# A change to a kernel

A Trainium2 kernel in raw Bass. Each change is traced through the code before it is run; then its result is given, and at the end why.

## The inputs

From the reference program:

~~~python
kernel_name = 'mk_xattn_ffn_d4_seqx_r8_e48c22'
~~~

The reference program's inputs, by name, type and shape:

~~~text
x: float32 [128, 64, 128]
ctx_1024: float32 [128, 64, 128]
mask_Bx1xSxS2_ff0: float32 [128, 1, 64, 64]
mask_SxS2_bk1: bool [64, 64]
L0_xattn_w_q: float32 [128, 128]
L0_xattn_w_k: float32 [128, 128]
L0_xattn_w_v: float32 [128, 128]
L0_xattn_w_o: float32 [128, 128]
L0_ffn_W: float32 [128, 128]
L0_ffn_Wp: float32 [32, 128]
L0_ffn_bp: float32 [32]
L0_ffn_sim: float32 [32, 4]
L0_ffn_temp: float32 [1]
L0_ffn_Wd0: float32 [1, 128]
L0_ffn_Wu0: float32 [128, 1]
L0_ffn_Wd1: float32 [2, 128]
L0_ffn_Wu1: float32 [128, 2]
L0_ffn_Wd2: float32 [4, 128]
L0_ffn_Wu2: float32 [128, 4]
L0_ffn_Wd3: float32 [8, 128]
L0_ffn_Wu3: float32 [128, 8]
L1_xattn_Wq: float32 [128, 128]
L1_xattn_Wk: float32 [128, 128]
L1_xattn_Wv: float32 [128, 128]
L1_xattn_bv: float32 [128]
L1_xattn_Wo: float32 [128, 128]
L1_xattn_bo: float32 [128]
L1_ffn_gate_w: float32 [16, 128]
L1_ffn_w1: float32 [16, 128, 64]
L1_ffn_w3: float32 [16, 128, 64]
L1_ffn_w2: float32 [16, 64, 128]
L2_xattn_wo_w: float32 [128, 128]
L2_xattn_wo_b: float32 [128]
L2_ffn_W_r: float32 [128, 128]
L2_ffn_W_k: float32 [128, 128]
L2_ffn_W_v: float32 [128, 128]
L2_ffn_mu_r: float32 [128]
L2_ffn_mu_k: float32 [128]
L3_xattn_Wq: float32 [128, 128]
L3_xattn_bq: float32 [128]
L3_xattn_Wk: float32 [128, 128]
L3_xattn_bk: float32 [128]
L3_xattn_Wv: float32 [128, 128]
L3_xattn_bv: float32 [128]
L3_xattn_Wo: float32 [128, 128]
L3_xattn_bo: float32 [128]
L3_ffn_wqkv: float32 [2, 128, 1536]
L3_ffn_q_scale: float32 [2, 64]
L3_ffn_k_scale: float32 [2, 64]
L3_ffn_wo: float32 [2, 512, 128]
L3_ffn_ln_g: float32 [2, 128]
L3_ffn_ln_b: float32 [2, 128]
L3_ffn_w1: float32 [2, 128, 682]
L3_ffn_b1: float32 [2, 682]
L3_ffn_w2: float32 [2, 341, 128]
L3_ffn_b2: float32 [2, 128]
~~~

## The kernel

This version passes the check below. Parts that the changes do not touch are left out, as marked.

~~~python
from contextlib import ExitStack
import numpy as np
import concourse.bass as bass
from concourse import mybir
F32 = mybir.dt.float32
ACT = mybir.ActivationFunctionType
ALU = mybir.AluOpType
AX = mybir.AxisListType.X
P = 128
S = 64
NSEQ = 128
TILES = NSEQ * S // P
GT = 4
GROUPS = TILES // GT
GTOK = GT * P
GSEQ = GTOK // S
HEADS = 16
HD = P // HEADS
PAIRS = HEADS // 2
VC = HD + 1
LN_EPS = 1e-5
PROJ, RANKS = 32, (1, 2, 4, 8)
NLR, RSUM = len(RANKS), sum(RANKS)
ROUTE = PROJ + NLR + RSUM
LOG_SCALE = 20
EXPERTS, INTER, TOPK = 16, 64, 4
EC = EXPERTS * INTER // P
LHEADS, LD, LPAIRS = 8, 64, 4
INNER = LHEADS * LD
HALF = LD // 2
DEPTH = 2
HID = 341
# ... lines 33 to 42 stand in the diff
    def at(self, g, k):
        return g * self.per + (self.base + k)
def build_program(nc, w, x_in, ctx_t, mask_l2, mask_l3, out):
    with ExitStack() as ctx:
        def sb(name, shape, dt=F32):
            return ctx.enter_context(nc.sbuf_tensor(name, shape, dt))
# ... lines 49 to 55 stand in the diff
            for s in signals.values():
                s.closes(groups)
        x = sb("x", [P, TILES, P])
        ident = sb("ident", [P, P])
        ones = sb("ones", [P, P])
        attn_w = {n: sb("w_" + n, [P, P]) for n in (
            "L0_q", "L0_k", "L0_v", "L0_o", "L1_q", "L1_k", "L1_v", "L1_o", "L2_o",
            "L3_q", "L3_k", "L3_v", "L3_o")}
        row_bias = {n: sb("b_" + n, [P, P]) for n in ("L1_v", "L1_o", "L2_o", "L3_v", "L3_o")}
        col_bias = {n: sb("b_" + n, [P, 1]) for n in ("L3_q", "L3_k")}
        mask_l1_sb = sb("mask_l1_sb", [P, S])
        mask_l3_sb = sb("mask_l3_sb", [P, S])
        mask_l3_in = sb("mask_l3_in", [P, S], mybir.dt.uint8)
        xi = [sb(f"xi{i}", [P, GT, P]) for i in range(2)]
        ci = [sb(f"ci{i}", [P, GSEQ, 2, S]) for i in range(2)]
        kblk = [sb(f"kblk{i}", [P, HEADS, GTOK]) for i in range(2)]
        q_t = [sb(f"q_t{i}", [P, GTOK]) for i in range(2)]
        k_t = sb("k_t", [P, GTOK])
        v2 = [sb(f"v2{i}", [P, GSEQ, PAIRS, 2, VC]) for i in range(2)]
        x_norm = sb("x_norm", [P, GT, P])
        x_norm_t = sb("x_norm_t", [P, GTOK])
        bn = sb("bn", [P, GT, 6])
        mean = sb("mean", [P, GT])
        mean_gap = sb("mean_gap", [P, GT])
        dev = sb("dev", [P, GT])
        var_eps = sb("var_eps", [P, GT])
        var_log = sb("var_log", [P, GT])
        r0 = sb("r0", [P, GT])
        r_sq = sb("r_sq", [P, GT])
        rstd = sb("rstd", [P, GT])
        probs = [sb(f"probs{i}", [P, HEADS, S]) for i in range(2)]
        row_max = [sb(f"row_max{i}", [P, HEADS]) for i in range(2)]
# ... lines 88 to 126 left out
        ps_scores = [ctx.enter_context(nc.psum_tensor(f"ps_s{i}", [P, 2, 512], F32)) for i in range(2)]
        ps_pt = [ctx.enter_context(nc.psum_tensor(f"ps_pt{i}", [P, 512], F32)) for i in range(2)]
        ps_o = ctx.enter_context(nc.psum_tensor("ps_o", [P, 512], F32))
        ps_pj = ctx.enter_context(nc.psum_tensor("ps_pj", [P, 512], F32))
# ... lines 131 to 147 left out
                      (b_up1[l][:, :], w["b_up1"][l]), (w_dn[l][:, :, :], w["dn"][l]),
                      (b_dn[l][0:1, :], w["b_dn"][l]), (ln_gb[l][:, :], w["ln"][l])]
        with nc.Block() as block:
            @block.sync
            def _(sp):
                sp.wait_ge(zeroed.sem, 8 + DEPTH)
                for dst, src in loads:
                    sp.dma_start(dst, src).then_inc(loaded.sem, 16)
                sp.wait_ge(loaded.sem, 16 * len(loads))
            @block.vector
            def _(dve):
                for n in row_bias:
                    dve.memset(row_bias[n][:, :], 0.0).then_inc(zeroed.sem, 1)
                dve.memset(ones[:, :], 1.0).then_inc(zeroed.sem, 1)
                dve.memset(w_up[:, :], 0.0).then_inc(zeroed.sem, 1)
                dve.memset(gates[:, :, :], 0.0).then_inc(zeroed.sem, 1)
                for l in range(DEPTH):
                    dve.memset(b_dn[l][:, :], 0.0).then_inc(zeroed.sem, 1)
                for i in range(2):
                    dve.memset(kblk[i][:, :, :], 0.0).then_inc(zeroed.sem, 1)
                    dve.memset(v2[i][:, :, :, :, :], 0.0).then_inc(zeroed.sem, 1)
                dve.wait_ge(zeroed.sem, 12 + DEPTH)
                for i in range(2):
                    for j in range(2):
                        dve.memset(v2[i][j * S:(j + 1) * S, :, :, j, HD:VC], 1.0).then_inc(marked.sem, 1)
                dve.wait_ge(loaded.sem, 16 * len(loads))
                dve.tensor_scalar(mask_l3_sb[:, :], mask_l3_in[:, :], -NEG, NEG, ALU.mult, ALU.add)\
                   .then_inc(marked.sem, 1)
            @block.gpsimd
            def _(pool):
                pool.memset(ident[:, :], 0.0).then_inc(drawn.sem, 1)
                pool.wait_ge(drawn.sem, 1)
                pool.affine_select(out=ident[:, :], in_=ident[:, :], compare_op=ALU.not_equal, fill=1.0,
                                   base=0, pattern=[[-1, P]], channel_multiplier=1).then_inc(drawn.sem, 1)
                pool.wait_ge(drawn.sem, 2)
                pool.memset(mask_l1_sb[:, :], 0.0).then_inc(drawn.sem, 1)
                for b in range(2):
                    rows = mask_l1_sb[b * S:(b + 1) * S, :]
                    pool.wait_ge(drawn.sem, 3 + 2 * b)
                    pool.affine_select(out=rows, in_=rows, compare_op=ALU.is_gt, fill=NEG,
                                       base=0, pattern=[[-1, S]], channel_multiplier=1)\
                        .then_inc(drawn.sem, 1)
                    pool.wait_ge(drawn.sem, 4 + 2 * b)
                    pool.memset(rows[0:1, 0:1], 0.0).then_inc(drawn.sem, 1)
                pool.wait_ge(drawn.sem, 7)
                pool.memset(causal[:, :], 0.0).then_inc(drawn.sem, 1)
                for b in range(2):
                    rows = causal[b * S:(b + 1) * S, :]
                    pool.wait_ge(drawn.sem, 8 + b)
                    pool.affine_select(out=rows, in_=rows, compare_op=ALU.is_ge, fill=NEG,
                                       base=0, pattern=[[-1, S]], channel_multiplier=1)\
                        .then_inc(drawn.sem, 1)
                pool.wait_ge(drawn.sem, 10)
                pool.memset(pick_expert[:, :, :], 0.0).then_inc(drawn.sem, 1)
                pool.wait_ge(drawn.sem, 11)
                picks = pick_expert[:, :, :].rearrange("p c (j i) -> p c j i", j=2)
                pool.affine_select(out=picks, in_=picks, compare_op=ALU.not_equal, fill=1.0, base=0,
                                   pattern=[[-2, EC], [-1, 2], [0, INTER]], channel_multiplier=1)\
                    .then_inc(drawn.sem, 1)
        sp_turn = signal("sp_turn")
        dve_turn = signal("dve_turn")
        x_loaded = signal("x_loaded")
        stored = signal("stored")
        bn_done = signal("bn_done")
        var_ready = signal("var_ready")
        ln_ready = signal("ln_ready")
        r0_ready = signal("r0_ready")
        newton = signal("newton")
        x_norm_ready = signal("x_norm_ready")
        xt_in_psum = signal("xt_in_psum")
        xt_ready = signal("xt_ready")
        added = signal("added")
        def open_front(added_per, norm=True):
            for s, per in ((x_loaded, 16), (stored, 16), (xt_in_psum, 1), (xt_ready, 1), (added, added_per)):
                s.opens(per)
            if norm:
                for s, per in ((bn_done, GT + 6), (var_ready, 1), (ln_ready, 1), (r0_ready, 1), (newton, 4),
                               (x_norm_ready, GT)):
                    s.opens(per)
        def norm_stats(dve, g, par, src=xi):
            dve.wait_ge(x_loaded.sem, x_loaded.at(g, 16))
            for u in range(GT):
                dve.bn_stats(bn[:, u, :], src[par][:, u, :]).then_inc(bn_done.sem, 1)
            dve.wait_ge(bn_done.sem, bn_done.at(g, GT))
            dve.tensor_tensor(mean[:, :], bn[:, :, 1], bn[:, :, 4], ALU.add).then_inc(bn_done.sem, 1)
            dve.tensor_tensor(mean_gap[:, :], bn[:, :, 1], bn[:, :, 4], ALU.subtract)\
               .then_inc(bn_done.sem, 1)
            dve.tensor_tensor(dev[:, :], bn[:, :, 2], bn[:, :, 5], ALU.add).then_inc(bn_done.sem, 1)
            dve.wait_ge(bn_done.sem, bn_done.at(g, GT + 3))
            dve.tensor_scalar(mean[:, :], mean[:, :], 0.5, None, ALU.mult).then_inc(bn_done.sem, 1)
            dve.tensor_tensor(mean_gap[:, :], mean_gap[:, :], mean_gap[:, :], ALU.mult)\
               .then_inc(bn_done.sem, 1)
            dve.tensor_scalar(dev[:, :], dev[:, :], 1.0 / P, LN_EPS, ALU.mult, ALU.add)\
               .then_inc(bn_done.sem, 1)
            dve.wait_ge(bn_done.sem, bn_done.at(g, GT + 6))
            dve.scalar_tensor_tensor(out=var_eps[:, :], in0=mean_gap[:, :], scalar=0.25,
                                     in1=dev[:, :], op0=ALU.mult, op1=ALU.add)\
               .then_inc(var_ready.sem, 1)
        def normalise(dve, g, par, src=xi):
            dve.wait_ge(r0_ready.sem, r0_ready.at(g, 1))
            dve.tensor_tensor(r_sq[:, :], r0[:, :], r0[:, :], ALU.mult).then_inc(newton.sem, 1)
            dve.wait_ge(newton.sem, newton.at(g, 1))
            dve.tensor_tensor(r_sq[:, :], r_sq[:, :], var_eps[:, :], ALU.mult).then_inc(newton.sem, 1)
            dve.wait_ge(newton.sem, newton.at(g, 2))
            dve.tensor_scalar(r_sq[:, :], r_sq[:, :], -0.5, 1.5, ALU.mult, ALU.add)\
               .then_inc(newton.sem, 1)
            dve.wait_ge(newton.sem, newton.at(g, 3))
            dve.tensor_tensor(rstd[:, :], r0[:, :], r_sq[:, :], ALU.mult).then_inc(newton.sem, 1)
            dve.wait_ge(newton.sem, newton.at(g, 4))
            dve.wait_ge(xt_in_psum.sem, xt_in_psum.at(g, 0))
            for u in range(GT):
                dve.tensor_scalar(x_norm[:, u, :], src[par][:, u, :], mean[:, u:u + 1],
                                  rstd[:, u:u + 1], ALU.subtract, ALU.mult)\
                   .then_inc(x_norm_ready.sem, 1)
        def root(act, g):
            act.wait_ge(var_ready.sem, var_ready.at(g, 1))
            act.activation(var_log[:, :], var_eps[:, :], ACT.Ln).then_inc(ln_ready.sem, 1)
            act.wait_ge(ln_ready.sem, ln_ready.at(g, 1))
            act.wait_ge(newton.sem, newton.at(g, 0))
            act.activation(r0[:, :], var_log[:, :], ACT.Exp, scale=-0.5).then_inc(r0_ready.sem, 1)
        def transpose_x(pe, g):
            pe.wait_ge(x_norm_ready.sem, x_norm_ready.at(g, GT))
            for u in range(GT):
                last = pe.transpose(ps_pj[:, u * P:(u + 1) * P], x_norm[:, u, :], ident[:, :])
            last.then_inc(xt_in_psum.sem, 1)
        def cross_attention(name, scale, mask=None, mask_per_seq=None, project=True, relu=False):
# ... lines 274 to 278 left out
            c_loaded = signal("c_loaded", 32)
            m_loaded = signal("m_loaded", 16 if mask_per_seq is not None else 0)
            k_placed = signal("k_placed", 16 * HEADS)
            k_in_psum = signal("k_in_psum", 1 if project else 0)
            kt_ready = signal("kt_ready", 1 if project else 0)
            v_in_psum = signal("v_in_psum", 2)
            v_even = signal("v_even", 2)
            v_odd = signal("v_odd", 2)
            q_in_psum = signal("q_in_psum", 1 if project else 0)
            qt_ready = signal("qt_ready", 1 if project else 0)
            scored = signal("scored", GT)
            max_ready = signal("max_ready", GT)
            mask_added = signal("mask_added", GT if masked else 0)
            shifted = signal("shifted", GT)
            exp_ready = signal("exp_ready", GT)
            turned = signal("turned", 2 * GT, 2)
            pt_low = signal("pt_low", GT)
            pt_high = signal("pt_high", GT)
            summed = signal("summed", GT)
            rec_ready = signal("rec_ready", 2 * GT)
            o_ready = signal("o_ready", 2 * GT)
            ot_in_psum = signal("ot_in_psum", GT)
            ot_ready = signal("ot_ready", GT)
            y_ready = signal("y_ready", GT)
            q_src = q_t
            q_signal = qt_ready if project else xt_ready
            with nc.Block() as block:
                @block.sync
                def _(sp):
                    def load(g, par, wait_store):
                        if wait_store:
                            sp.wait_ge(stored.sem, stored.at(g - 1, 0))
                            sp.sem_inc(sp_turn.sem, 1)
                        sp.dma_start(xi[par][:, :, :], x[:, bass.ds(g * GT, GT), :]).then_inc(x_loaded.sem, 16)
                        if wait_store:
                            sp.wait_ge(v_in_psum.sem, v_in_psum.at(g - 1, 0))
                            sp.sem_inc(sp_turn.sem, 1)
                            if not project:
                                sp.wait_ge(k_placed.sem, k_placed.at(g - 1, 0))
                                sp.sem_inc(sp_turn.sem, 1)
                            if mask_per_seq is not None:
                                sp.wait_ge(mask_added.sem, mask_added.at(g - 1, 0))
                                sp.sem_inc(sp_turn.sem, 1)
                                sp.wait_ge(bn_done.sem, bn_done.at(g - 1, 1))
                            sp.sem_inc(sp_turn.sem, 1)
                        src = ctx_t[:, bass.ds(g * GTOK, GTOK)].rearrange("p (b k) -> p b k", k=S)
                        for j in range(2):
                            sp.dma_start(ci[par][:, :, j, :], src).then_inc(c_loaded.sem, 16)
                        if mask_per_seq is not None:
                            sp.dma_start(mask2[par][:, :, :], mask_per_seq[:, bass.ds(g * GT, GT), :])\
                              .then_inc(m_loaded.sem, 16)
                    def place_keys(g, par, wait_scores):
                        if project:
                            sp.wait_ge(kt_ready.sem, kt_ready.at(g, 1))
                        else:
                            sp.wait_ge(c_loaded.sem, c_loaded.at(g, 32))
                        sp.sem_inc(sp_turn.sem, 1)
                        if wait_scores:
                            sp.wait_ge(scored.sem, scored.at(g - 1, 1))
                        sp.sem_inc(sp_turn.sem, 1)
                        src = k_t[:, :] if project else ci[par][:, :, 0, :]
                        for h in range(HEADS):
# ... lines 341 to 344 left out
                            sp.dma_start(dst, src[rows]).then_inc(k_placed.sem, 16)
                    def body(g, par, ahead=True):
# ... lines 347 to 349 left out
                        sp.wait_ge(added.sem, added.at(g, GT))
                        sp.sem_inc(sp_turn.sem, 1)
                        sp.dma_start(x[:, bass.ds(g * GT, GT), :], xi[par][:, :, :]).then_inc(stored.sem, 16)
# ... lines 353 to 359 left out
                    sp.wait_ge(stored.sem, stored.at(GROUPS, 0))
                @block.vector
                def _(dve):
                    def values_even(g, par, wait_use):
                        if wait_use:
                            dve.wait_ge(summed.sem, summed.at(g - 1, 0))
                        for c in range(2):
                            dve.wait_ge(v_in_psum.sem, v_in_psum.at(g, c + 1))
                            src = ps_pj[0:S, :].rearrange("p (b r j d) -> p b r j d", b=4, r=PAIRS, j=2)
                            dve.tensor_copy(v2[par][0:S, 4 * c:4 * c + 4, :, 0, 0:HD], src[:, :, :, 0, :])\
                               .then_inc(v_even.sem, 1)
                    def softmax(g, u, par):
                        s = u % 2
                        scores = ps_scores[s][:, :, :].rearrange("p a (h k) -> p (a h) k", k=S)
                        dve.wait_ge(scored.sem, scored.at(g, u + 1))
                        dve.wait_ge(turned.sem, turned.at(g, 2 * u))
                        if masked:
# ... lines 377 to 381 left out
                            dve.tensor_tensor(probs[s][:, :, :], scores, m, ALU.add).then_inc(mask_added.sem, 1)
                            scores = probs[s][:, :, :]
                            dve.wait_ge(mask_added.sem, mask_added.at(g, u + 1))
                        dve.tensor_reduce(row_max[s][:, :], scores, AX, ALU.max).then_inc(max_ready.sem, 1)
                        dve.wait_ge(max_ready.sem, max_ready.at(g, u + 1))
                        dve.tensor_tensor(probs[s][:, :, :], scores,
                                          row_max[s][:, :].unsqueeze(2).broadcast_to([P, HEADS, S]),
                                          ALU.subtract).then_inc(shifted.sem, 1)
                    def turn_high(g, u):
                        dve.wait_ge(turned.sem, turned.at(g, 2 + 2 * u + 2))
                        dve.wait_ge(summed.sem, summed.at(g, u))
                        dve.tensor_copy(probs_t[:, 4:8, :], ps_pt[1][:, :].rearrange("p (r t) -> p r t", r=4))\
                           .then_inc(pt_high.sem, 1)
                    def divide(g, u):
                        dve.wait_ge(summed.sem, summed.at(g, u + 1))
                        dve.wait_ge(ot_in_psum.sem, ot_in_psum.at(g, u))
                        acc = ps_o[:, 0:PAIRS * 2 * 2 * VC].rearrange("p (r b j c) -> p r b j c", b=2, j=2, c=VC)
                        for b in range(2):
                            rows = slice(b * S, (b + 1) * S)
                            dve.reciprocal(rec[rows, :, :], acc[rows, :, b, :, HD]).then_inc(rec_ready.sem, 1)
                        for b in range(2):
                            rows = slice(b * S, (b + 1) * S)
                            dve.wait_ge(rec_ready.sem, rec_ready.at(g, 2 * u + b + 1))
                            dve.tensor_tensor(o[rows, :, :].rearrange("p (r j) d -> p r j d", j=2),
                                              acc[rows, :, b, :, 0:HD],
                                              rec[rows, :, :].unsqueeze(3).broadcast_to([S, PAIRS, 2, HD]),
                                              ALU.mult).then_inc(o_ready.sem, 1)
                    def add_residual(g, u, par):
                        dve.wait_ge(y_ready.sem, y_ready.at(g, u + 1))
                        y = ps_pt[1][:, 0:P]
                        xu = xi[par][:, u, :]
                        if relu:
                            dve.scalar_tensor_tensor(out=xu, in0=y, scalar=0.0, in1=xu, op0=ALU.max,
                                                     op1=ALU.add).then_inc(added.sem, 1)
                        else:
                            dve.tensor_tensor(xu, y, xu, ALU.add).then_inc(added.sem, 1)
                    def body(g, par, ahead=True):
                        nxt, other = g + 1, 1 - par
                        if ahead:
                            if mask_per_seq is not None:
                                dve.wait_ge(m_loaded.sem, m_loaded.at(nxt, 16))
# ... lines 423 to 440 left out
                    if mask_per_seq is not None:
                        dve.wait_ge(m_loaded.sem, m_loaded.at(0, 16))
# ... lines 443 to 452 left out
                def _(act):
                    def keys(g):
                        if not project:
                            return
                        act.wait_ge(k_in_psum.sem, k_in_psum.at(g, 1))
                        act.wait_ge(k_placed.sem, k_placed.at(g, 0))
                        if bk is None:
                            act.activation(k_t[:, :], ps_pj[:, :], ACT.Copy).then_inc(kt_ready.sem, 1)
                        else:
                            act.activation(k_t[:, :], ps_pj[:, :], ACT.Identity, bias=bk[:, 0:1])\
                               .then_inc(kt_ready.sem, 1)
                    def values_odd(g, par, wait_use):
                        if wait_use:
                            act.wait_ge(summed.sem, summed.at(g - 1, 0))
                        for c in range(2):
                            act.wait_ge(v_in_psum.sem, v_in_psum.at(g, c + 1))
                            src = ps_pj[S:P, :].rearrange("p (b r j d) -> p b r j d", b=4, r=PAIRS, j=2)
                            act.activation(v2[par][S:P, 4 * c:4 * c + 4, :, 1, 0:HD], src[:, :, :, 1, :], ACT.Copy)\
                               .then_inc(v_odd.sem, 1)
                    def x_transposed(g, par, wait_use):
                        act.wait_ge(xt_in_psum.sem, xt_in_psum.at(g, 1))
                        if project:
                            act.wait_ge(q_in_psum.sem, q_in_psum.at(g, 0))
                            act.activation(x_norm_t[:, :], ps_pj[:, :], ACT.Copy).then_inc(xt_ready.sem, 1)
                        else:
                            if wait_use:
                                act.wait_ge(scored.sem, scored.at(g - 1, 0))
                            act.activation(q_t[par][:, :], ps_pj[:, :], ACT.Copy).then_inc(xt_ready.sem, 1)
                    def queries(g, par, wait_use):
                        if not project:
                            return
                        act.wait_ge(q_in_psum.sem, q_in_psum.at(g, 1))
                        if wait_use:
                            act.wait_ge(scored.sem, scored.at(g - 1, 0))
                        if bq is None:
                            act.activation(q_t[par][:, :], ps_pj[:, :], ACT.Copy).then_inc(qt_ready.sem, 1)
                        else:
                            act.activation(q_t[par][:, :], ps_pj[:, :], ACT.Identity, bias=bq[:, 0:1])\
                               .then_inc(qt_ready.sem, 1)
                    def exponentials(g, u):
                        act.wait_ge(shifted.sem, shifted.at(g, u + 1))
                        p = probs[u % 2][:, :, :]
                        act.activation(p, p, ACT.Exp, scale=scale).then_inc(exp_ready.sem, 1)
                    def turn_low(g, u):
                        act.wait_ge(turned.sem, turned.at(g, 2 + 2 * u + 1))
                        act.wait_ge(summed.sem, summed.at(g, u))
                        act.activation(probs_t[:, 0:4, :], ps_pt[0][:, :].rearrange("p (r t) -> p r t", r=4),
                                       ACT.Copy).then_inc(pt_low.sem, 1)
                    def o_transposed(g, u):
                        act.wait_ge(ot_in_psum.sem, ot_in_psum.at(g, u + 1))
                        act.wait_ge(y_ready.sem, y_ready.at(g, u))
                        act.activation(o_t[:, :], ps_pt[0][:, 0:P], ACT.Copy).then_inc(ot_ready.sem, 1)
# ... lines 505 to 542 left out
                def _(pe):
                    pe.sem_inc(turned.sem, 2)
                    def project_kv(g, par):
                        pe.wait_ge(c_loaded.sem, c_loaded.at(g, 32))
                        pe.wait_ge(q_signal.sem, q_signal.at(g, 0))
                        if project:
                            pe.matmul(ps_pj[:, :], wk[:, :], ci[par][:, :, 0, :], start=True, stop=True)\
                              .then_inc(k_in_psum.sem, 1)
                        for c in range(2):
                            if c == 0 and project:
                                pe.wait_ge(kt_ready.sem, kt_ready.at(g, 1))
                            if c == 1:
                                pe.wait_ge(v_even.sem, v_even.at(g, 1))
                                pe.wait_ge(v_odd.sem, v_odd.at(g, 1))
# ... lines 557 to 563 left out
                            last.then_inc(v_in_psum.sem, 1)
                    def free_bank(g):
                        pe.wait_ge(v_even.sem, v_even.at(g, 2))
                        pe.wait_ge(v_odd.sem, v_odd.at(g, 2))
                    def project_q(g):
                        if not project:
                            return
                        pe.wait_ge(xt_ready.sem, xt_ready.at(g, 1))
                        pe.matmul(ps_pj[:, :], wq[:, :], x_norm_t[:, :], start=True, stop=True)\
                          .then_inc(q_in_psum.sem, 1)
                    def scores(g, u, par, reuse):
                        if u == 0:
                            pe.wait_ge(q_signal.sem, q_signal.at(g, 1))
                            pe.wait_ge(k_placed.sem, k_placed.at(g, 16 * HEADS))
                        if reuse:
                            free = mask_added if masked else shifted
# ... lines 580 to 586 left out
                        last.then_inc(scored.sem, 1)
                    def transpose_probs(g, u):
                        pe.wait_ge(exp_ready.sem, exp_ready.at(g, u + 1))
                        flat = probs[u % 2][:, :, :].rearrange("p h k -> p (h k)")
                        for c in range(2):
                            free = pt_high if c else pt_low
                            pe.wait_ge(free.sem, free.at(g, u))
                            done = added if c else ot_ready
# ... lines 595 to 598 left out
                            last.then_inc(turned.sem, 1)
                    def weigh_values(g, u, par):
                        pe.wait_ge(pt_low.sem, pt_low.at(g, u + 1))
                        pe.wait_ge(pt_high.sem, pt_high.at(g, u + 1))
                        if u == 0:
                            pe.wait_ge(v_even.sem, v_even.at(g, 2))
                            pe.wait_ge(v_odd.sem, v_odd.at(g, 2))
                        pe.wait_ge(o_ready.sem, o_ready.at(g, 2 * u))
# ... lines 607 to 610 left out
                        last.then_inc(summed.sem, 1)
                    def project_o(g, u, last_turned):
                        pe.wait_ge(o_ready.sem, o_ready.at(g, 2 * u + 2))
                        pe.wait_ge(pt_low.sem, pt_low.at(g, last_turned + 1))
                        pe.transpose(ps_pt[0][:, 0:P], o[:, :, :].rearrange("p h d -> p (h d)"), ident[:, :])\
                          .then_inc(ot_in_psum.sem, 1)
                        pe.wait_ge(ot_ready.sem, ot_ready.at(g, u + 1))
                        pe.wait_ge(pt_high.sem, pt_high.at(g, last_turned + 1))
                        pe.wait_ge(added.sem, added.at(g, u))
# ... lines 620 to 623 left out
                        last.then_inc(y_ready.sem, 1)
# ... lines 625 to 662 left out
        def move_windows(sp, added_per):
            def load(g, par):
                sp.dma_start(xi[par][:, :, :], x[:, bass.ds(g * GT, GT), :]).then_inc(x_loaded.sem, 16)
            def body(g, par, ahead=True):
                if ahead:
                    sp.wait_ge(stored.sem, stored.at(g, 0))
                    sp.sem_inc(sp_turn.sem, 1)
                    sp.wait_ge(bn_done.sem, bn_done.at(g, 1))
                    sp.sem_inc(sp_turn.sem, 1)
                    load(g + 1, 1 - par)
                sp.wait_ge(added.sem, added.at(g, added_per))
                sp.sem_inc(sp_turn.sem, 1)
                sp.dma_start(x[:, bass.ds(g * GT, GT), :], xi[par][:, :, :]).then_inc(stored.sem, 16)
# ... lines 676 to 681 left out
            sp.wait_ge(stored.sem, stored.at(GROUPS, 0))
# ... lines 683 to 688 left out
        class Steps:
            def __init__(self, eng, sig, g, k=0):
                self.eng, self.sig, self.g, self.k = eng, sig, g, k
            def __call__(self, ins):
                self.k += 1
                ins.then_inc(self.sig.sem, 1)
                self.eng.wait_ge(self.sig.sem, self.sig.at(self.g, self.k))
        def copy_x_transposed(act, g, par, used, used_value):
            act.wait_ge(xt_in_psum.sem, xt_in_psum.at(g, 1))
            if used is not None:
                act.wait_ge(used.sem, used_value)
            act.activation(q_t[par][:, :], ps_pj[:, :], ACT.Copy).then_inc(xt_ready.sem, 1)
# ... lines 701 to 748 left out
        def low_rank_experts():
            open_front(1)
            route_in_psum = signal("route_in_psum", 1)
            chain = signal("chain", 25)
            norm_ready = signal("norm_ready", 1)
            root_steps = signal("root_steps", 2)
            logit_ready = signal("logit_ready", 1)
            expo_ready = signal("expo_ready", 1)
            gates_ready = signal("gates_ready", NLR)
            gates_in_psum = signal("gates_in_psum", 1)
            gates_t_ready = signal("gates_t_ready", 1)
            y_done = signal("y_done", 1)
            with nc.Block() as block:
# ... lines 762 to 765 left out
                def _(pe):
                    def route_and_base(g, par):
                        pe.wait_ge(xt_ready.sem, xt_ready.at(g, 1))
                        pe.wait_ge(chain.sem, chain.at(g, 0))
# ... lines 770 to 773 left out
                        last.then_inc(route_in_psum.sem, 1)
                        pe.wait_ge(added.sem, added.at(g, 0))
# ... lines 776 to 778 left out
                    def up(g):
                        pe.wait_ge(gates_ready.sem, gates_ready.at(g, NLR))
                        pe.wait_ge(gates_t_ready.sem, gates_t_ready.at(g, 0))
                        for u in range(GT):
                            last = pe.transpose(ps_pt[1][:, u * P:(u + 1) * P], gates[:, u, :], ident[:, :])
                        last.then_inc(gates_in_psum.sem, 1)
                        pe.wait_ge(gates_t_ready.sem, gates_t_ready.at(g, 1))
# ... lines 786 to 788 left out
                        last.then_inc(y_done.sem, 1)
                    def body(g, par, ahead):
                        route_and_base(g, par)
                        if ahead:
                            pe.wait_ge(xt_ready.sem, xt_ready.at(g, 1))
# ... lines 794 to 798 left out
                def _(act):
                    def body(g, par, ahead):
                        act.wait_ge(norm_ready.sem, norm_ready.at(g, 1))
                        act.activation(tiny["b"][:, :], tiny["a"][:, :], ACT.Ln).then_inc(root_steps.sem, 1)
                        act.wait_ge(root_steps.sem, root_steps.at(g, 1))
                        act.activation(tiny["c"][:, :], tiny["b"][:, :], ACT.Exp, scale=-0.5)\
                           .then_inc(root_steps.sem, 1)
                        if ahead:
                            root(act, g + 1)
                        act.wait_ge(logit_ready.sem, logit_ready.at(g, 1))
                        act.activation(small["b"][:, :, 0:NLR], small["a"][:, :, 0:NLR], ACT.Exp)\
                           .then_inc(expo_ready.sem, 1)
                        if ahead:
                            copy_x_transposed(act, g + 1, 1 - par, y_done, y_done.at(g, 0))
                        act.wait_ge(gates_in_psum.sem, gates_in_psum.at(g, 1))
                        act.wait_ge(y_done.sem, y_done.at(g, 0))
                        act.activation(gates_t[0][:, :], ps_pt[1][:, :], ACT.Copy).then_inc(gates_t_ready.sem, 1)
# ... lines 816 to 819 left out
                def _(dve):
                    def col(t, i):
                        return small[t][:, :, i]
                    def body(g, par, ahead):
                        step = Steps(dve, chain, g)
                        if ahead:
                            norm_stats(dve, g + 1, 1 - par)
                        dve.wait_ge(route_in_psum.sem, route_in_psum.at(g, 1))
# ... lines 828 to 833 left out
                        dve.tensor_scalar(tiny["a"][:, :], tiny["d"][:, :], 1e-24, float(2 ** LOG_SCALE),
                                          ALU.max, ALU.mult).then_inc(norm_ready.sem, 1)
                        if ahead:
                            normalise(dve, g + 1, 1 - par)
                        dve.wait_ge(norm_ready.sem, norm_ready.at(g, 1))
                        dve.wait_ge(root_steps.sem, root_steps.at(g, 2))
# ... lines 840 to 848 left out
                        dve.tensor_tensor(lg, lg, tiny["e"][:, :].unsqueeze(2).broadcast_to([P, GT, NLR]),
                                          ALU.subtract).then_inc(logit_ready.sem, 1)
                        dve.wait_ge(logit_ready.sem, logit_ready.at(g, 1))
# ... lines 852 to 858 left out
                        dve.wait_ge(expo_ready.sem, expo_ready.at(g, 1))
# ... lines 860 to 865 left out
                        dve.wait_ge(gates_in_psum.sem, gates_in_psum.at(g, 0))
                        at = 0
                        for i, r in enumerate(RANKS):
                            dve.tensor_tensor(gates[:, :, at:at + r], rs[:, :, PROJ + NLR + at:PROJ + NLR + at + r],
                                              small["e"][:, :, i:i + 1].broadcast_to([P, GT, r]), ALU.mult)\
                               .then_inc(gates_ready.sem, 1)
                            at += r
                        while step.k < 25:
                            step.k += 1
                            dve.sem_inc(chain.sem, 1)
                        dve.wait_ge(y_done.sem, y_done.at(g, 1))
                        flat = xi[par][:, :, :].rearrange("p u c -> p (u c)")
                        dve.tensor_tensor(flat, ps_o[:, :], flat, ALU.add).then_inc(added.sem, 1)
# ... lines 879 to 882 left out
        def mixture():
            open_front(1)
            CH = 16
            router_in_psum = signal("route_in_psum", 1)
            router_copied = signal("router_copied", 1)
            chain = signal("chain", CH)
            picked = signal("picked", 1)
            top_ready = signal("top_ready", GT)
            logit_ready = signal("logit_ready", 1)
            expo_ready = signal("expo_ready", 1)
            gates_ready = signal("gates_ready", 1)
            gates_in_psum = signal("gates_in_psum", 1)
            gates_t_ready = signal("gates_t_ready", 1)
            hidden_in_psum = signal("hidden_in_psum", EC)
            silu_done = signal("silu_done", EC, 2)
            times_up = signal("times_up", EC, 2)
            weighted = signal("weighted", EC, 2)
            mixed = signal("mixed", EC, 2)
# ... lines 901 to 904 left out
            with nc.Block() as block:
# ... lines 906 to 909 left out
                def _(pe):
                    pe.sem_inc(mixed.sem, 2)
                    def router(g, par):
                        pe.wait_ge(xt_ready.sem, xt_ready.at(g, 1))
# ... lines 914 to 917 left out
                    def transpose_gates(g):
                        pe.wait_ge(gates_ready.sem, gates_ready.at(g, 1))
                        for u in range(GT):
                            last = pe.transpose(ps_pj[:, u * P:(u + 1) * P], gates[:, u, :], ident[:, :])
                        last.then_inc(gates_in_psum.sem, 1)
                    def hidden(g, c, par):
                        s = c % 2
                        if c == 0:
                            pe.wait_ge(gates_t_ready.sem, gates_t_ready.at(g, 1))
                        pe.wait_ge(silu_done.sem, silu_done.at(g, c + 1))
                        pe.matmul(bank_g[s], w_1[:, 2 * c:2 * c + 2, :].rearrange("p e i -> p (e i)"),
                                  q_t[par][:, :], start=True, stop=True)
                        pe.wait_ge(times_up.sem, times_up.at(g, c + 1))
                        pe.matmul(bank_u[s], w_3[:, 2 * c:2 * c + 2, :].rearrange("p e i -> p (e i)"),
                                  q_t[par][:, :], start=True, stop=True)
                        pe.wait_ge(weighted.sem, weighted.at(g, c + 1))
                        pe.matmul(bank_s[s], pick_expert[:, c, :], gates_t[par][:, :], start=True, stop=True)\
                          .then_inc(hidden_in_psum.sem, 1)
                    def mix(g, c):
                        pe.wait_ge(weighted.sem, weighted.at(g, c + 3))
                        if c == 0:
                            pe.wait_ge(added.sem, added.at(g, 0))
# ... lines 940 to 943 left out
                        last.then_inc(mixed.sem, 1)
# ... lines 945 to 961 left out
                def _(act):
                    act.sem_inc(silu_done.sem, 2)
                    def exps(g):
                        act.wait_ge(logit_ready.sem, logit_ready.at(g, 1))
                        act.activation(small["b"][:, :, :], small["a"][:, :, :], ACT.Exp).then_inc(expo_ready.sem, 1)
                    def copy_gates(g, par):
                        act.wait_ge(gates_in_psum.sem, gates_in_psum.at(g, 1))
                        act.activation(gates_t[par][:, :], ps_pj[:, :], ACT.Copy).then_inc(gates_t_ready.sem, 1)
                    def silu(g, c):
                        act.wait_ge(hidden_in_psum.sem, hidden_in_psum.at(g, c + 1))
                        act.wait_ge(mixed.sem, mixed.at(g, c + 1))
                        act.activation(hid[c % 2][:, :], bank_g[c % 2], ACT.Silu).then_inc(silu_done.sem, 1)
                    def body(g, par, ahead):
                        for c in range(EC):
# ... lines 976 to 978 left out
                            if ahead and c == 3:
                                copy_x_transposed(act, g + 1, 1 - par, mixed, mixed.at(g, 2))
# ... lines 981 to 990 left out
                def _(dve):
                    dve.sem_inc(times_up.sem, 2)
                    dve.sem_inc(weighted.sem, 2)
                    def choose(g):
                        step = Steps(dve, chain, g)
                        lg, pick, eq = small["c"][:, :, :], small["d"][:, :, :], small["e"][:, :, :]
                        dve.wait_ge(router_in_psum.sem, router_in_psum.at(g, 1))
                        dve.tensor_copy(lg, ps_pj[:, 0:GT * EXPERTS].rearrange("p (u e) -> p u e", u=GT))\
                           .then_inc(router_copied.sem, 1)
                        dve.wait_ge(router_copied.sem, router_copied.at(g, 1))
                        dve.sem_inc(dve_turn.sem, 1)
                        for u in range(GT):
                            dve.max(top8[:, u, :], small["c"][:, u, :]).then_inc(top_ready.sem, 1)
                        dve.wait_ge(top_ready.sem, top_ready.at(g, GT))
                        dve.tensor_tensor(small["a"][:, :, :], lg, top8[:, :, 0:1].broadcast_to([P, GT, EXPERTS]),
                                          ALU.subtract).then_inc(logit_ready.sem, 1)
# ... lines 1007 to 1022 left out
                    def weigh(g):
                        step = Steps(dve, chain, g, CH - 2)
                        dve.wait_ge(expo_ready.sem, expo_ready.at(g, 1))
                        kept = small["h"][:, :, :]
                        dve.wait_ge(chain.sem, chain.at(g, CH - 2))
                        dve.tensor_tensor(kept, small["b"][:, :, :], small["d"][:, :, :], ALU.mult)\
                           .then_inc(picked.sem, 1)
                        dve.wait_ge(picked.sem, picked.at(g, 1))
                        step(dve.tensor_reduce(tiny["b"][:, :], kept, AX, ALU.add))
                        step(dve.reciprocal(tiny["b"][:, :], tiny["b"][:, :]))
                        dve.wait_ge(gates_in_psum.sem, gates_in_psum.at(g, 0))
                        dve.tensor_tensor(gates[:, :, 0:EXPERTS], kept,
                                          tiny["b"][:, :].unsqueeze(2).broadcast_to([P, GT, EXPERTS]), ALU.mult)\
                           .then_inc(gates_ready.sem, 1)
                    def combine(g, c):
                        h = hid[c % 2][:, :]
                        dve.wait_ge(silu_done.sem, silu_done.at(g, c + 3))
                        dve.tensor_tensor(h, h, bank_u[c % 2], ALU.mult).then_inc(times_up.sem, 1)
                        dve.wait_ge(times_up.sem, times_up.at(g, c + 3))
                        dve.tensor_tensor(h, h, bank_s[c % 2], ALU.mult).then_inc(weighted.sem, 1)
                    def body(g, par, ahead):
# ... lines 1044 to 1053 left out
                        dve.wait_ge(mixed.sem, mixed.at(g, EC + 2))
                        flat = xi[par][:, :, :].rearrange("p u c -> p (u c)")
                        dve.tensor_tensor(flat, ps_o[:, :], flat, ALU.add).then_inc(added.sem, 1)
# ... lines 1057 to 1062 left out
        def channel_mix():
            open_front(1)
            damped = signal("damped", 2)
            blended = signal("blended", 4)
            rk_in_psum = signal("rk_in_psum", 2)
            relu_done = signal("relu_done", 1)
            squared = signal("squared", 1)
            v_done = signal("v_done", 1)
            sig = signal("sig", 1)
            chain = signal("chain", 3)
# ... lines 1073 to 1075 left out
            with nc.Block() as block:
# ... lines 1077 to 1080 left out
                def _(pe):
                    def body(g, par, ahead):
                        pe.wait_ge(blended.sem, blended.at(g, 4))
                        pe.wait_ge(relu_done.sem, relu_done.at(g, 0))
                        pe.matmul(bank_k, w_mix["k"][:, :], blend["k"][:, :], start=True, stop=True)\
                          .then_inc(rk_in_psum.sem, 1)
                        pe.wait_ge(sig.sem, sig.at(g, 0))
# ... lines 1088 to 1090 left out
                        last.then_inc(rk_in_psum.sem, 1)
                        if ahead:
                            transpose_x(pe, g + 1)
                        pe.wait_ge(squared.sem, squared.at(g, 1))
                        pe.wait_ge(chain.sem, chain.at(g, 0))
# ... lines 1096 to 1098 left out
                        last.then_inc(v_done.sem, 1)
# ... lines 1100 to 1102 left out
                def _(act):
                    def body(g, par, ahead):
                        if ahead:
                            root(act, g + 1)
                        act.wait_ge(rk_in_psum.sem, rk_in_psum.at(g, 1))
                        act.wait_ge(v_done.sem, v_done.at(g, 0))
                        act.activation(k_act[:, :], bank_k, ACT.Relu).then_inc(relu_done.sem, 1)
                        act.wait_ge(rk_in_psum.sem, rk_in_psum.at(g, 2))
                        act.wait_ge(added.sem, added.at(g, 0))
                        act.activation(expo[:, :], bank_r, ACT.Exp, scale=-1.0).then_inc(sig.sem, 1)
                        if ahead:
                            copy_x_transposed(act, g + 1, 1 - par, blended, blended.at(g, 4))
# ... lines 1115 to 1118 left out
                def _(pool):
                    def body(g, par, ahead):
                        pool.wait_ge(relu_done.sem, relu_done.at(g, 1))
                        pool.tensor_tensor(k_act[:, :], k_act[:, :], k_act[:, :], ALU.mult).then_inc(squared.sem, 1)
# ... lines 1123 to 1164 left out
        shift_loaded = signal("shift_loaded")
# ... lines 1166 to 1279 left out
        def local_attention(l):
            open_front(GT, norm=False)
            shift_loaded.opens(3 * 16)
            qk_in_psum = signal("qk_in_psum", 2 * GT)
            v_in_psum = signal("lv_in_psum", GT)
            squared = signal("l_squared", 2 * GT)
            norms = signal("norms", 3 * GT)
            l_root = signal("l_root", 2 * GT)
            l_newton = signal("l_newton", 4 * GT)
            products = signal("products", 6 * GT)
            rotated = signal("rotated", 2 * GT)
            unit = signal("unit", 2 * GT)
            qk_turned = signal("qk_turned", 2 * GT)
            q_copied = signal("q_copied", GT)
            k_copied = signal("k_copied", 2 * GT)
            v_copied = signal("v_copied", 2 * GT)
            scored = signal("scored", GT)
            mask_added = signal("mask_added", GT)
            max_ready = signal("max_ready", GT)
            shifted = signal("shifted", GT)
            exp_ready = signal("exp_ready", GT)
            sums_ready = signal("sums_ready", GT)
            rec_ready = signal("rec_ready", GT)
            turned = signal("turned", GT)
            pt_copied = signal("pt_low", GT)
            summed = signal("summed", GT)
            o_ready = signal("o_ready", GT)
            ot_in_psum = signal("ot_in_psum", GT)
            ot_copied = signal("ot_ready", GT)
            y_ready = signal("y_ready", GT)
# ... lines 1310 to 1580 left out
        def gated_mlp(l):
            NC = len(HC)
# ... lines 1583 to 1585 left out
            g_in_psum = signal("g_in_psum", NC)
            a_in_psum = signal("a_in_psum", NC)
            gelu_done = signal("gelu_done", NC)
            gated = signal("gated", NC)
            y_done = signal("y_done", 1)
            unparked = signal("unparked", 1 if last else 0)
# ... lines 1592 to 1705 left out
def rotary_tables():
# ... lines 1707 to 1710 left out
    base = (half + np.float32(0.4 * LD)) / np.float32(1.4 * LD)
# ... lines 1712 to 1777 left out
~~~

## The check

Each version is built for the chip and then run in the instruction-level simulator with its race detector on. The run must end, and the outputs must be finite and agree with the reference within bounds. A version can fail by a data race, a semaphore race, a deadlock, NaN or inf, wrong values, a read of memory that it has not written, or a refusal by the build. The simulator fills memory that was never written with NaN and refuses most reads of bytes that still belong to an earlier tile.

## Change 1, to the kernel above

~~~diff
--- before.py
+++ after.py
@@ -33,10 +33,13 @@
 HC = [(c * P, min(P, HID - c * P)) for c in range((HID + P - 1) // P)]
 NEG = -(2.0 ** 100)
 class Signal:
-    def __init__(self, sem):
-        self.sem, self.base, self.per, self.ahead = sem, 0, 0, 0
+    def __init__(self, sem, starter):
+        self.sem, self.starter, self.base, self.per, self.ahead = sem, starter, 0, 0, 0
     def opens(self, per, ahead=0):
         self.per, self.ahead = per, ahead
+        if per and self.base == 0:
+            self.starter.sem_inc(self.sem, 1)
+            self.base = 1
     def closes(self, groups):
         self.base += self.per * groups + self.ahead
         self.per = self.ahead = 0
@@ -49,7 +52,7 @@
         signals = {}
         def signal(name, per=0, ahead=0):
             if name not in signals:
-                signals[name] = Signal(ctx.enter_context(nc.semaphore(name)))
+                signals[name] = Signal(ctx.enter_context(nc.semaphore(name)), nc.gpsimd)
             signals[name].opens(per, ahead)
             return signals[name]
         def close_stage(groups=GROUPS):
~~~

### Trace

1. Hunks.
 - `Signal.__init__` also stores `starter`.
 - `opens` now emits `self.starter.sem_inc(self.sem, 1)` and sets `base = 1` when `per` is nonzero and `base` is 0.
 - `signal` passes `nc.gpsimd`, so Pool raises every such semaphore.
 - No SBUF tensor, PSUM bank or shape changes; only semaphore values and the Pool stream do.

2. Which semaphores are raised? `signal("sp_turn")` and `signal("dve_turn")` have `per=0` when created, so no increment comes there. `x_loaded`, `stored` and `bn_done` are created with 0, then raised at their first `open_front`. The setup waits use raw constants, such as `zeroed.sem, 8 + DEPTH` and `drawn.sem, 7`. The lines that create those signals are left out; only a nonzero `per` there would shift them.

3. Do counts still agree? `at` returns `g * per + base + k`. For `x_loaded`, group 0 gives 16 + 1 = 17: one starter plus one load. Group 1 gives 33, and group 15 gives 257. `closes(16)` makes the base 1 + 256 = 257, so the next stage opens without another starter. For `bn_done`, `per` is 10: group 0 waits are 5, 8 and 11, group 1 starts at 11, and the close gives 161. Totals agree.

4. Are ahead counts still right? `turned` has `per=8, ahead=2`. The starter gives 1 and `pe.sem_inc(turned.sem, 2)` gives 3. The `turn_low` wait for u=0 is `at(0, 3)` = 4, that is 3 plus the first transpose half. The close adds 8·16 + 2, giving 131. The sum is right once everything has arrived, so no deadlock follows from arithmetic.

5. Can a first wait hang? `at(0, 0)` was 0 and is now 1, for example `pe.wait_ge(q_signal.sem, q_signal.at(g, 0))`. Pool's starters are emitted before the stage's `with nc.Block()` and wait on nothing of that stage. They eventually arrive, so the hang suspicion closes.

6. Is the starter ordered with the producer's increments? Apart from `squared`, which Pool itself raises, the producers in the printed code are PE, DVE, ACT and DMAs; the starter is on Pool. The language of semaphores treats engines as unsynchronised, and the Trainium skill's architecture overview says they run in parallel with their own streams, synchronised only through semaphores. The printed stage code has no wait that separates all the starters from the bodies. The starter precedes the block in program text, but that alone orders only Pool. Whether entering a block adds a barrier is not visible.

7. Does that matter for a real wait? In `softmax(0, 0)`, DVE executes `dve.wait_ge(turned.sem, turned.at(g, 2 * u))`, value 1. By size alone, either of two increments could meet it: Pool's +1 or PE's +2. For u=1 the value is 3: by size alone, Pool's 1 plus PE's 2 could meet it, or PE's 2 plus the first completed transpose half. Thus one wait likely has several sets of increments. Before the change, the wait values were 0 and 2, the latter met by PE's initial increment before any Pool involvement.

8. Is `turned` special? In `mixture`, `pe.sem_inc(mixed.sem, 2)` and the starter give the same shape. `act.wait_ge(mixed.sem, mixed.at(g, c + 1))` at c=0 waits for 2: PE's 2 alone meets it, while the intended prefix includes Pool's 1. `silu_done`, `times_up` and `weighted` repeat it with ACT's or DVE's `sem_inc`. For `silu_done`, PE's wait at c=0 is also 2, met by ACT's 2 without the starter.

9. Does early passage corrupt data? Without the starter, the count lags the intended total by one, so producers must do more before a wait passes. These early passages do not let a consumer pass before its intended data. Finite wrong values are therefore not supported; the defect is ambiguous synchronisation.

10. What of DMA semaphores? `x_loaded`, `c_loaded`, `k_placed` and `stored` now hold 1 before DMA increments of 16, and waits become 17, 33 or 257. The Trainium skill's DMA page asks for a dedicated semaphore that is 0 at first DMA use, with waits in multiples of 16. The starter breaks that advice: Pool and DMA both update one semaphore. It also warns that partial completions of two transfers can fill one count. The full 16 plus 1 still adds up here. A build refusal is possible, but no printed check establishes it.

11. Weighing: counts and progress hold. The first finding is the unordered Pool increment beside the producer's increments on started semaphores, likely at the `turned` wait of 1. The race detector is expected to report a semaphore race. An unseen block-entry barrier would order the starters and permit a pass. Refusal over a DMA semaphore ranks next.

Verdict before the run: it fails with a semaphore race (chance of passing: 27 in 100).

### Result

The version failed with a semaphore race.

~~~text
SemaphoreRace: DVE (I-446) waits for semaphore $131 scored >= 2, which can be met by Pool (I-204) (incremented it to 1), PE (I-1286) (incremented it to 2) and also by PE (I-1286) (incremented it to 2), PE (I-1290) (incremented it to 3): on hardware the wait may pass after either.
~~~

## Trying a fix

Steps 6 and 11 found this: on `scored` ($131), Pool's starter I-204 and PE's I-1286 reach DVE's wait for 2 (I-446), but PE's I-1286 and I-1290 do too. Every producing engine must wait for the starter first; mending `opens` covers every started semaphore.

~~~diff
--- before.py
+++ after.py
@@ -39,5 +39,7 @@
         self.per, self.ahead = per, ahead
         if per and self.base == 0:
-            self.starter.sem_inc(self.sem, 1)
+            self.starter[0].sem_inc(self.sem, 1)
+            for eng in self.starter[1:]:
+                eng.wait_ge(self.sem, 1)
             self.base = 1
     def closes(self, groups):
@@ -53,5 +55,6 @@
         def signal(name, per=0, ahead=0):
             if name not in signals:
-                signals[name] = Signal(ctx.enter_context(nc.semaphore(name)), nc.gpsimd)
+                signals[name] = Signal(ctx.enter_context(nc.semaphore(name)),
+                                       (nc.gpsimd, nc.tensor, nc.vector, nc.scalar, nc.sync))
             signals[name].opens(per, ahead)
             return signals[name]
~~~

PE, DVE, ACT and SP each wait for 1 before the stage's block, so their later increments, and those of DMAs they issue, follow Pool's starter. Such increments are also ordered after the one that each new wait counts, so these waits should not race. Counts stay unchanged and Pool waits for nothing new. The remaining risks are an objection to DMA semaphores that start at 1, or left-out code that opens a signal inside a block. Chance of passing: 84 in 100.

The patched version passed the check.

The pass confirms that the four waits per starter order PE's increments, and those of the other producers, behind Pool's; the patched version was not run on a chip. The patch cures the fault and keeps Pool as starter. It adds some order: on `scored`, the waits of DVE, ACT and SP are not needed. "Every producing engine must wait for the starter first" is too strong: a producer could raise its own starter.

## Why change 1 failed

The message gives the rule: a wait may not be met by different sets of increments. An increment that the wait did not count is safe if it is ordered after the wait or after the increments that it counted. Before the change, every printed increment of `scored` came from PE, in PE's own order, so each count had one set; the lines that raise it in `local_attention` are left out.

For this wait only the checker objects: a missing Pool increment makes DVE wait for more PE work, and Pool's increment still arrives.

The trace in hindsight. The forecast was right. Steps 6 and 7 decided it; step 6 holds, and on `scored` no printed wait orders Pool's starter before PE's increments, so several sets of increments meet one wait. They chose `turned` as the clearest case, while the message names `scored`. The recount gives 17, 33 and 257 for `x_loaded`, 5, 8, 11 and 161 for `bn_done`, and 4 and 131 for `turned`.

Step 6 left block entry open; the result settles that it does not order starters issued just before the block. Step 10's possible refusal did not occur. The nonzero start of the DMA semaphores remains in the patched version, which passed, so the check accepts it; that settles nothing about the chip. Step 2 rested partly on left-out creation lines.

To carry over. When an initial offset is added to a semaphore from another engine, check for each wait that it cannot be met by different sets of increments; it cannot if every increment it does not count is ordered after the wait or after the increments that it counted. Ordering the offset before the producer's first increment is one way to keep this. Agreeing totals do not show that each wait has a single set of increments that meets it.
